# Pre-summed adjacency for the neighbour-count and mask units, with the bias-count units and bias matmul moved later in the first layer

A Trainium2 kernel in raw Bass, reviewed for correctness before it was run.

## The reference

~~~python
import numpy as np
import jax
import jax.numpy as jnp
def _softmax(x, axis=-1):
    return jax.nn.softmax(x, axis=axis)
def _gelu(x):
    return jax.nn.gelu(x, approximate=True)
def _silu(x):
    return jax.nn.silu(x)
def _sigmoid(x):
    return jax.nn.sigmoid(x)
def _layernorm(x, axis=-1, eps=1e-05):
    m = jnp.mean(x, axis=axis, keepdims=True)
    v = jnp.var(x, axis=axis, keepdims=True)
    return (x - m) / jnp.sqrt(v + eps)
def _scatter_add(tgt, idx, src, axis=0):
    return tgt.at[idx].add(src)
def _segment_sum(src, seg, n):
    return jax.ops.segment_sum(src, seg, n)
kernel_name = 'mk_gnn_preln_d2_gnn_r32_8db48f'
def setup_inputs(seed: int=0):
    np.random.seed(seed)
    _w = jnp.asarray
    def _rec_inputs():
        import jax
        import jax.numpy as jnp
        _gk = jax.random.key(seed)
        x = -6.415e-05 + 1 * jax.random.normal(jax.random.fold_in(_gk, 1), (625, 512), jnp.float32)
        src = jax.random.randint(jax.random.fold_in(_gk, 2), (10000,), 0, 625, jnp.int32)
        dst = jax.random.randint(jax.random.fold_in(_gk, 3), (10000,), 0, 625, jnp.int32)
        _o = jnp.argsort(dst, stable=True)
        src = src[_o]
        dst = dst[_o]
        edge_type_3 = jax.random.randint(jax.random.fold_in(_gk, 13), (10000,), 0, 3, jnp.int32)
        node_type_3 = jax.random.randint(jax.random.fold_in(_gk, 14), (625,), 0, 3, jnp.int32)
        return (x, src, dst, edge_type_3, node_type_3)
    x, src, dst, edge_type_3, node_type_3 = _rec_inputs()
    def _L0_gnn_setup():
        import jax, jax.numpy as jnp
        import numpy as np
        N_NODES = 625
        N_EDGES = 150000
        D_IN = 512
        D_OUT = 512
        N_REL = 3
        N_NT = 3
        key = jax.random.key(seed)
        ks = jax.random.split(key, 8)
        x = jax.random.normal(ks[0], (N_NODES, D_IN), dtype=jnp.float32)
        W_rel = jax.random.normal(ks[1], (N_REL, D_IN, D_OUT), dtype=jnp.float32) * 0.02
        b_rel = jnp.zeros((N_REL, D_OUT), dtype=jnp.float32)
        W_self = jax.random.normal(ks[2], (N_NT, D_IN, D_OUT), dtype=jnp.float32) * 0.02
        b_self = jnp.zeros((N_NT, D_OUT), dtype=jnp.float32)
        edge_src = jax.random.randint(ks[3], (N_EDGES,), 0, N_NODES, dtype=jnp.int32)
        edge_dst = jax.random.randint(ks[4], (N_EDGES,), 0, N_NODES, dtype=jnp.int32)
        edge_type = jax.random.randint(ks[5], (N_EDGES,), 0, N_REL, dtype=jnp.int32)
        node_type = jax.random.randint(ks[6], (N_NODES,), 0, N_NT, dtype=jnp.int32)
        return {'x': x, 'W_rel': W_rel, 'b_rel': b_rel, 'W_self': W_self, 'b_self': b_self, 'edge_src': edge_src, 'edge_dst': edge_dst, 'edge_type': edge_type, 'node_type': node_type}
    _L0_gnn_all = _L0_gnn_setup()
    _L0_gnn_in = {k: v for k, v in _L0_gnn_all.items() if k in ('W_rel', 'b_rel', 'W_self', 'b_self')}
    del _L0_gnn_all
    def _L1_gnn_setup():
        import jax, jax.numpy as jnp
        import numpy as np
        from math import sqrt
        N = 50000
        E = 25000
        D_EMB = 512
        DK = 64
        DV = 64
        HEADS = 8
        def _attention_message(Q, K, V, senders, receivers, n_nodes):
            scale = 1.0 / sqrt(Q.shape[-1])
            scores = jnp.einsum('ehd,ehd->eh', Q[receivers], K[senders]) * scale
            smax = jax.ops.segment_max(scores, receivers, num_segments=n_nodes)
            ex = jnp.exp(scores - smax[receivers])
            denom = jax.ops.segment_sum(ex, receivers, num_segments=n_nodes)
            att = ex / denom[receivers]
            out = jax.ops.segment_sum(att[:, :, None] * V[senders], receivers, num_segments=n_nodes)
            return (out, att)
        key = jax.random.key(seed)
        k1, k2, k3, k4 = jax.random.split(key, 4)
        x = jax.random.normal(k1, (N, D_EMB), dtype=jnp.float32)
        edge_index = jax.random.randint(k2, (2, E), 0, N, dtype=jnp.int64)
        out_qkv = (2 * DK + DV) * HEADS
        W_qkv = jax.random.normal(k3, (out_qkv, D_EMB), dtype=jnp.float32) / sqrt(D_EMB)
        b_qkv = jnp.zeros((out_qkv,), dtype=jnp.float32)
        W_ff = jax.random.normal(k4, (D_EMB, DV * HEADS), dtype=jnp.float32) / sqrt(DV * HEADS)
        b_ff = jnp.zeros((D_EMB,), dtype=jnp.float32)
        return {'x': x, 'edge_index': edge_index, 'W_qkv': W_qkv, 'b_qkv': b_qkv, 'W_ff': W_ff, 'b_ff': b_ff}
    _L1_gnn_all = _L1_gnn_setup()
    _L1_gnn_in = {k: v for k, v in _L1_gnn_all.items() if k in ('W_qkv', 'b_qkv', 'W_ff', 'b_ff')}
    del _L1_gnn_all
    return {'x': x, 'src': src, 'dst': dst, 'edge_type_3': edge_type_3, 'node_type_3': node_type_3, 'L0_gnn_W_rel': _L0_gnn_in['W_rel'], 'L0_gnn_b_rel': _L0_gnn_in['b_rel'], 'L0_gnn_W_self': _L0_gnn_in['W_self'], 'L0_gnn_b_self': _L0_gnn_in['b_self'], 'L1_gnn_W_qkv': _L1_gnn_in['W_qkv'], 'L1_gnn_b_qkv': _L1_gnn_in['b_qkv'], 'L1_gnn_W_ff': _L1_gnn_in['W_ff'], 'L1_gnn_b_ff': _L1_gnn_in['b_ff']}
def reference(x, src, dst, edge_type_3, node_type_3, L0_gnn_W_rel, L0_gnn_b_rel, L0_gnn_W_self, L0_gnn_b_self, L1_gnn_W_qkv, L1_gnn_b_qkv, L1_gnn_W_ff, L1_gnn_b_ff):
    import jax
    import jax.numpy as jnp
    def _L0_gnn_ref(x, W_rel, b_rel, W_self, b_self, edge_src, edge_dst, edge_type, node_type):
        import jax, jax.numpy as jnp
        import numpy as np
        N_NODES = 625
        N_EDGES = 150000
        D_IN = 512
        D_OUT = 512
        N_REL = 3
        N_NT = 3
        xr = jnp.einsum('nd,rde->rne', x, W_rel)
        msg = xr[edge_type, edge_src] + b_rel[edge_type]
        agg = jax.ops.segment_sum(msg, edge_dst, num_segments=N_NODES)
        xs = jnp.einsum('nd,tde->tne', x, W_self)
        h_self = xs[node_type, jnp.arange(N_NODES)] + b_self[node_type]
        return jax.nn.relu(h_self + agg)
    def _L1_gnn_ref(x, edge_index, W_qkv, b_qkv, W_ff, b_ff):
        import jax, jax.numpy as jnp
        import numpy as np
        from math import sqrt
        N = 50000
        E = 25000
        D_EMB = 512
        DK = 64
        DV = 64
        HEADS = 8
        def _attention_message(Q, K, V, senders, receivers, n_nodes):
            scale = 1.0 / sqrt(Q.shape[-1])
            scores = jnp.einsum('ehd,ehd->eh', Q[receivers], K[senders]) * scale
            smax = jax.ops.segment_max(scores, receivers, num_segments=n_nodes)
            ex = jnp.exp(scores - smax[receivers])
            denom = jax.ops.segment_sum(ex, receivers, num_segments=n_nodes)
            att = ex / denom[receivers]
            out = jax.ops.segment_sum(att[:, :, None] * V[senders], receivers, num_segments=n_nodes)
            return (out, att)
        n_nodes = x.shape[0]
        qkv = x @ W_qkv.T + b_qkv
        Q, K, V = jnp.split(qkv, [DK * HEADS, 2 * DK * HEADS], axis=-1)
        Q = Q.reshape(n_nodes, HEADS, DK)
        K = K.reshape(n_nodes, HEADS, DK)
        V = V.reshape(n_nodes, HEADS, DV)
        senders, receivers = (edge_index[0], edge_index[1])
        msg, _ = _attention_message(Q, K, V, senders, receivers, n_nodes)
        out = msg.reshape(n_nodes, HEADS * DV) @ W_ff.T + b_ff
        return out
    edge_index = jnp.stack([src, dst])
    h = jnp.maximum(_layernorm(x, axis=-1), 0.0)
    x = x + _L0_gnn_ref(h, L0_gnn_W_rel, L0_gnn_b_rel, L0_gnn_W_self, L0_gnn_b_self, src, dst, edge_type_3, node_type_3)
    h = jnp.maximum(_layernorm(x, axis=-1), 0.0)
    x = x + _L1_gnn_ref(h, edge_index, L1_gnn_W_qkv, L1_gnn_b_qkv, L1_gnn_W_ff, L1_gnn_b_ff)
    return x
_drawn_inputs = setup_inputs
def setup_inputs(seed=0):
    import zlib
    import numpy as np
    out = dict(_drawn_inputs(seed))
    spreads = {'L0_gnn_b_rel': (0.0, 0.1),
     'L0_gnn_b_self': (0.0, 0.1),
     'L1_gnn_b_qkv': (0.0, 0.1),
     'L1_gnn_b_ff': (0.0, 0.1)}
    factors = {}
    for name, (base, spread) in spreads.items():
        noise = np.random.default_rng([zlib.crc32(name.encode()), seed]).standard_normal(out[name].shape)
        drawn = base * np.exp(spread * noise) if base else spread * noise
        out[name] = jnp.asarray(drawn.astype(out[name].dtype))
    for name, factor in factors.items():
        out[name] = (out[name] * factor).astype(out[name].dtype)
    return out
~~~

## The kernel before

This version passed the check below.

Parts that the change does not touch are left out, as marked.

~~~python
from contextlib import ExitStack
import concourse.bass as bass
from concourse import mybir
F32 = mybir.dt.float32
F32R = mybir.dt.float32r
F16 = mybir.dt.float16
F8 = mybir.dt.float8e4
U32 = mybir.dt.uint32
I32 = mybir.dt.int32
ALU = mybir.AluOpType
ACT = mybir.ActivationFunctionType
AX = mybir.AxisListType
P = 128
BIG = 1.0e30
EPS = 1e-5
EXACT16 = 2048
def gnn_kernel(nc, x_d, src_d, dst_d, etype_d, ntype_d, wrel_d, brel_d, wself_d, bself_d,
               wqkv_d, bqkv_d, wff_d, bff_d, out_d):
    N, D = x_d.shape
    E = src_d.shape[0]
    R = wrel_d.shape[0]
    T = wself_d.shape[0]
    DK = 64
    H = D // DK
    KD = D // P
    NT = -(-N // P)
    NP = NT * P
    LAST = N - (NT - 1) * P
    EVEN = LAST // 16 * 16
    EL = 125
    EC = E // EL
    WIN = 32
    NW = NP // WIN
    G, F = 6, 1
    PIPE_FROM, PIPE_OVER = 8, 11
    HALF = NP // 2
    NK = N + N % 2
    KEY_COLS = (HALF, NK - HALF)
    SORTED = NT + T - 1
    SP = SORTED * P
    KEYS = NT * R * WIN
    SCALE = float(DK) ** -0.5
    BG = 32
    BROWS = 2 * BG + R + T
    NS, NPR = 3, 6
    assert (N, D, E, R, T) == (625, 512, 10000, 3, 3) and EC * EL == E
    with ExitStack() as ctx:
        def sb(name, shape, dt):
            return ctx.enter_context(nc.sbuf_tensor(name, shape, dt))
        def sem(name):
            return ctx.enter_context(nc.semaphore(name))
# ... lines 52 to 89 left out
        Z_BYTES = 2 * KD * NP * 4
        W_BYTES = 2 * KD * D * 4
        RAW_BYTES = KD * D * 4
        ctx.enter_context(nc.sbuf_tensor("arena", [P, 167936 // 4], F32))
# ... lines 94 to 104 left out
        zT = [place("zT_even", o_z0, [P, 2, KD, NP], F32R), place("zT_odd", o_z1, [P, 2, KD, NP], F32R)]
        h2T = place("h2T", o_z1, [P, 2, KD, NP], F32R)
        w_hl = [place(f"w_hl{i}", o_w + i * W_BYTES, [P, 2, KD, D], F32R) for i in range(2)]
        raw = [place(f"raw{i}", o_raw + i * RAW_BYTES, [P, KD, D], F32) for i in range(2)]
        h16 = place("h16", o_r4, [P, 2, NT, D], F16)
        adjT = place("adjT", o_r4 + 10240, [P, NT, R, NP], F16)
        adjT_res = place("adjT_res", o_r4 + 29440, [P, NT, R, NP], F8)
        key_hot = place("key_hot", o_r4 + 39040, [P, 2, G, KEYS], F16)
        row_hot = place("row_hot", o_r4 + 50560, [P, 2, G, P], F16)
        further_key = place("further_key", o_r4 + 53632, [P, F, KEYS], F16)
        further_row = place("further_row", o_r4 + 54592, [P, F, P], F16)
        iota = place("iota", o_r4 + 54848, [P, KEYS], F16)
        picked = place("picked", o_r4 + 55808, [P, 2, NW * G], F32)
        picked_row = place("picked_row", o_r4 + 61504, [P, NW * G], F16)
        pick = place("pick", o_r4 + 56768, [EC, NW, G], F32)
        pick_iota = place("pick_iota", o_r4 + 57248, [EC, NW, G], F32)
        tiles_i = place("tiles_i", o_r4 + 57728, [EC, 2, EL], I32)
        mcount = place("mcount", o_r4 + 39040, [P, 2, 512], F32)
        edges_f = place("edges_f", o_r4 + 58752, [EC, 3, EL], F32)
        below = place("below", o_r4 + 60256, [P, P], F32)
        ones = place("ones", o_r4 + 60768, [P, P], F32)
        bounds = place("bounds", o_r4 + 64000, [1, 3, 32], I32)
        bounds_f = place("bounds_f", o_r4 + 64384, [1, 4, 32], F32)
        tile_iota = place("tile_iota", o_r4 + 61280, [P, 8], F32)
        full = place("full", o_r4 + 61312, [P, NT], F32)
        above = place("above", o_r4 + 61344, [P, T, NT], F32)
        place_f = place("place_f", o_r4 + 61408, [P, NT, T], F32)
        place_n = place("place_n", o_r4 + 61472, [P, NT], F32)
        zero_rows = place("zero_rows", o_ss, [P, D], F32)
        mlog = place("mlog", o_r4 + 43136, [P, 2, 512], F32)
        self_sum = place("self_sum", o_ss, [P, NT, D], F32)
        in0 = place("in0", o_z0, [P, NT, D], F32)
        wqkvT = place("wqkvT", o_r4, [P, 2, KD, 3 * D], F32R)
        wffT = place("wffT", o_r4 + 49152, [P, 2, KD, D], F32R)
        q_st = place("q_st", o_z0, [P, H, NP], F32R)
        k_hi = place("k_hi", o_z0 + 20480, [P, H, NP], F32R)
        k_lo = place("k_lo", o_z0 + 40960, [P, H, NP], F32R)
        v_sb = place("v_sb", o_z0 + 61440, [P, NT, D], F32)
# ... lines 143 to 149 left out
        sorted_d = nc.dram_tensor("sorted_rows", [SP, D], F32, kind="Internal").ap()
        self_d = nc.dram_tensor("self_rows", [SP, D], F32, kind="Internal").ap()
        norm_hl = place("norm_hl", o_r4 + 35328, [P, 2, H, DK], F32R)
        banks = ctx.enter_context(nc.psum_tensor("banks", [P, 8, 512], F32))
# ... lines 154 to 185 left out
        s_self = sem("s_self")
        s_var = sem("s_var")
        s_factor = sem("s_factor")
        s_std = sem("s_std")
        s_y0 = sem("s_y0")
        s_y = sem("s_y")
        s_h16hi = sem("s_h16hi")
        s_whi = sem("s_whi")
        s_wlo = sem("s_wlo")
        s_unit = sem("s_unit")
        s_uhi = sem("s_uhi")
        s_ufree = sem("s_ufree")
        s_gemm = sem("s_gemm")
        s_acc = sem("s_acc")
        s_mc = sem("s_mc")
        s_ln = sem("s_ln")
        s_h16lo = sem("s_h16lo")
        s_mask = sem("s_mask")
        s_qk = sem("s_qk")
        s_qhi = sem("s_qhi")
        s_kcp = sem("s_kcp")
        s_kcl = sem("s_kcl")
        s_kcd = sem("s_kcd")
        s_sc = sem("s_sc")
        s_smax = sem("s_smax")
        s_exp = sem("s_exp")
        s_tr = sem("s_tr")
        s_pta = sem("s_pta")
        s_ptd = sem("s_ptd")
        s_pv = sem("s_pv")
        s_norm = sem("s_norm")
        s_rb = sem("s_rb")
        s_rsb = sem("s_rsb")
        s_msg = sem("s_msg")
        s_mhi = sem("s_mhi")
        s_mlo = sem("s_mlo")
        s_ff = sem("s_ff")
        s_xb = sem("s_xb")
        s_fin = sem("s_fin")
        s_out = [sem("s_out0"), sem("s_out1")]
        def z_units(r):
            return [("z", r, dt, half) for dt in range(KD) for half in range(2)]
        schedule = [("cnt", 0, 0), ("cnt", 1, 0)] + z_units(0) + z_units(1)
        for it in range(NT):
            schedule += [("gemm", 0, it), ("m", it, 0), ("m", it, 1)]
        schedule += z_units(2)
        wt_units = [("wt", g, kt) for g in range(3) for kt in range(KD)]
        for it in range(NT):
            schedule += [("gemm", 1, it)] + wt_units[3 * it:3 * it + 3]
        schedule += [("wt", 3, 0), ("wt", 3, 1)]
        for it in range(NT):
            schedule += [("gemm", 2, it), ("sum", it)]
            if it >= 2:
                schedule.append(("h2T", it - 2, 0))
            schedule.append(("ln", it))
            if it == 0:
                schedule += [("wt", 3, 2), ("wt", 3, 3)]
        schedule += [("v", 0, 0), ("v", 1, 0), ("h2T", 3, 0), ("v", 2, 0), ("h2T", 4, 0), ("v", 3, 0), ("v", 4, 0)]
        schedule += [("k", a, half) for a in range(KD) for half in range(2)]
        schedule += [("q", a, half) for a in range(KD) for half in range(2)]
        ring = [u for u in schedule if u[0] not in ("gemm", "sum", "ln")]
        number = {u: n for n, u in enumerate(ring)}
        def bank(u):
            return banks[:, 5 + number[u] % 3, :]
# ... lines 250 to 259 left out
        m_units = [u for u in ring if u[0] == "m"]
        def m_cols(part):
            return (0, 4 * P) if part == 0 else (4 * P, P)
        TURN, PV, RB, FF, FF_STEP = 3.2, 2.8, 10.8, 2.2, 0.3
# ... lines 264 to 271 left out
        for it in range(NT):
            msg_at = max(pv_at[(it + 1) * KD - 1], it * H + RB) + 0.1
            placed += [((it + 1) * H, "norm", it), (it * H + RB, "rb", it)]
            if it < NT - 1:
                placed += [(msg_at, "msg", it * KD + a) for a in range(KD)]
                placed += [(msg_at + FF + FF_STEP * kt, "ff", it * KD + kt) for kt in range(KD)]
                placed.append((msg_at + FF + FF_STEP * (KD - 1) + 0.1, "out", it))
            else:
                pair_at = [max(pv_at[it * KD + a // 2 * 2 + 1], it * H + RB) + 0.1 for a in range(KD)]
                placed += [(pair_at[a], "msg", it * KD + a) for a in range(KD)]
                placed += [(pair_at[-1] + FF_STEP * kt, "ff", it * KD + kt) for kt in range(KD)]
                placed.append((pair_at[-1] + FF_STEP * KD, "out", it))
        attention = [(kind, n) for _, kind, n in sorted(placed, key=lambda step: step[0])]
        KCOPY = [(a, hh) for a in range(KD) for hh in range(2)]
        KCOPY_DVE = [(a, 1) for a in range(KD - 2, KD)]
        KCOPY_POOL = [c for c in KCOPY if c not in KCOPY_DVE]
        def pv_place(it, a):
            return banks[:, 4, a * P:(a + 1) * P] if it < NT - 1 else banks[:, a, 0:P]
        def split_count(n):
            return 4 * min(n, KD) + 2 * max(n - KD, 0)
        WINDOW_CHUNKS, PICK, PICKED, BOUNDS, EDGE_KEYS, MASKS, BIASES = 3, 6, 7, 10, 11, 14, 16
        BIASES_IN = 9 * 16
        FILLS = 25
        b_raw = ybuf[0:BROWS, 0, :]
        block = ctx.enter_context(nc.Block())
        @block.sync
        def _(sp):
            sp.dma_start(edges_i[:, 1, :], dst_d.rearrange("(c p) -> c p", p=EL)).then_inc(s_dst, 16)
            sp.dma_start(edges_i[:, 0, :], src_d.rearrange("(c p) -> c p", p=EL)).then_inc(s_edges, 16)
            sp.wait_ge(s_fill, 2)
            sp.dma_start(xs[:, 0:NT - 1, :], x_d[0:(NT - 1) * P, :].rearrange("(t p) d -> p t d", p=P)
                         ).then_inc(s_x, 16)
            sp.dma_start(xs[0:EVEN, NT - 1, :], x_d[(NT - 1) * P:(NT - 1) * P + EVEN, :]).then_inc(s_x, 16)
            sp.dma_start(xs[EVEN:LAST, NT - 1, :], x_d[(NT - 1) * P + EVEN:N, :]).then_inc(s_x, 16)
            sp.wait_ge(s_x, 48)
            def self_weights(t):
                sp.dma_start(w_self[:, t * KD * D:(t + 1) * KD * D].rearrange("p (k n) -> p k n", k=KD),
                             wself_d[t].rearrange("(k p) n -> p k n", p=P)).then_inc(s_wself[t], 16)
            self_weights(0)
# ... lines 311 to 316 left out
            for q in range(R + 4):
# ... lines 318 to 323 left out
                elif q >= 2:
                    sp.wait_ge(s_unit, number[("wt", q - 2 - R, KD - 1)] + 1)
                if q < R:
                    w = wrel_d[q].rearrange("(k p) n -> p k n", p=P)
# ... lines 328 to 332 left out
            for it in range(NT):
                rows = P if it < NT - 1 else EVEN
                sp.wait_ge(s_fin, it + 1)
                sp.dma_start(out_d[it * P:it * P + rows, :], ybuf[0:rows, it % 2, :]).then_inc(s_out[it % 2], 16)
            it = NT - 1
            sp.dma_start(out_d[it * P + EVEN:N, :], ybuf[EVEN:LAST, it % 2, :]).then_inc(s_out[it % 2], 16)
# ... lines 339 to 341 left out
        def _(pool):
# ... lines 343 to 360 left out
            pool.wait_ge(s_fill, 4)
            nc.gpsimd.tensor_copy(ident16[:], ident[:]).then_inc(s_fill, 1)
            nc.gpsimd.tensor_copy(ident_r[:], ident[:]).then_inc(s_ident, 1)
            nc.gpsimd.memset(zero_rows[:], 0.0).then_inc(s_fill, 1)
# ... lines 365 to 372 left out
            nc.gpsimd.affine_select(out=below[:], in_=ones[:], compare_op=ALU.is_gt, fill=0.0, base=0,
                                    pattern=[[1, P]], channel_multiplier=-1).then_inc(s_fill, 1)
            nc.gpsimd.memset(sel6[:], 0.0).then_inc(s_fill, 1)
            nc.gpsimd.memset(mask6[:], 0.0).then_inc(s_fill, 1)
            nc.gpsimd.memset(eps_c[:], EPS).then_inc(s_fill, 1)
            pool.wait_ge(s_fill, 20)
            for r in range(R):
                nc.gpsimd.memset(sel6[:, r, r:BROWS:BG], 1.0).then_inc(s_fill, 1)
            def weights_lo(q, kt):
                pool.wait_ge(s_whi, q + 1)
                nc.gpsimd.tensor_tensor(w_hl[q % 2][:, 1, kt], raw[q % 2][:, kt],
                                        w_hl[q % 2][:, 0, kt].bitcast(F32), ALU.subtract).then_inc(s_wlo, 1)
            pool.wait_ge(s_place, 1)
            pool.wait_ge(s_zero, 16)
# ... lines 387 to 403 left out
            for n, u in enumerate(m_units):
                _, it, part = u
                c0, cn = m_cols(part)
                pool.wait_ge(s_ln, n + 1)
                pool.wait_ge(s_ufree, number[u] + 1)
                nc.gpsimd.tensor_tensor(mask_add[:, it, c0:c0 + cn], mask_add[:, it, c0:c0 + cn],
                                        mlog[:, n % 2, 0:cn], ALU.subtract).then_inc(s_mask, 1)
            for kt in range(KD):
                weights_lo(2, kt)
            for it in range(NT):
                pool.wait_ge(s_bias, BIASES_IN)
                pool.wait_ge(s_y, it + 1)
                nc.gpsimd.tensor_tensor(xs[:, it, :], xs[:, it, :], bff_rows[:], ALU.add).then_inc(s_xb, 1)
            pool.wait_ge(s_xb, NT)
            for n, (a, hh) in enumerate(KCOPY_POOL):
# ... lines 419 to 422 left out
                nc.gpsimd.tensor_copy(k_lo[other:other + 64, 2 * a + hh, 0:NK],
                                      k_lo[me:me + 64, 2 * a + hh, 0:NK].bitcast(F32)).then_inc(s_kcl, 1)
            pool.wait_ge(s_kcl, len(KCOPY_POOL))
            for n in range(NT * KD):
                it, a = divmod(n, KD)
# ... lines 428 to 431 left out
        def _(act):
            act.dma_start(edges_i[:, 2, :], etype_d.rearrange("(c p) -> c p", p=EL)).then_inc(s_edges, 16)
            act.wait_ge(s_fill, 1)
            act.dma_start(ntype_i[0:NT - 1, :], ntype_d[0:(NT - 1) * P].rearrange("(t p) -> t p", p=P)
# ... lines 436 to 443 left out
            def weights_hi(q):
                act.wait_ge(s_raw[q % 2], 16 * (q // 2 + 1))
                if q < 2:
                    act.wait_ge(s_pipe, len(pipe))
                else:
                    act.wait_ge(s_gemm, q - 1)
                nc.scalar.activation(w_hl[q % 2][:, 0], raw[q % 2][:], ACT.Copy).then_inc(s_whi, 1)
            def standard_deviation(layer, t0, t1, count):
                act.wait_ge(s_var, count)
                nc.scalar.activation(rstd[:, layer, t0:t1, 0], mv[:, layer, t0:t1, 1], ACT.Sqrt,
                                     bias=eps_c[:]).then_inc(s_std, 1)
            def store_window(w):
                act.wait_ge(s_slot, G * (w + 1))
                nc.scalar.activation(adjT[:, :, :, w * WIN:(w + 1) * WIN],
                                     banks[:, w % 2, 0:NT * R * WIN].rearrange("p (t r i) -> p t r i", t=NT, r=R),
                                     ACT.Copy).then_inc(s_adj, 1)
            act.wait_ge(s_fill, FILLS)
            nc.scalar.activation(warm[:, 0:1], eps_c[:], ACT.Sqrt)
# ... lines 462 to 477 left out
            def unit_part(u):
                kind = u[0]
                if kind not in ("z", "wt", "h2T", "q", "k"):
                    return
                act.wait_ge(s_unit, number[u] + 1)
                if kind == "h2T":
                    it = u[1]
# ... lines 485 to 494 left out
                elif kind == "wt":
                    _, g, kt = u
                    if u == ("wt", 0, 0):
                        act.wait_ge(s_mask, len(m_units))
                    to = wqkvT[:, 0, kt, g * D:(g + 1) * D] if g < 3 else wffT[:, 0, kt, :]
                    ins = nc.scalar.activation(to, bank(u), ACT.Copy)
# ... lines 501 to 523 left out
            for w in range(NW):
# ... lines 525 to 528 left out
                if w == 4:
                    act.wait_ge(s_bias, BIASES_IN)
                    nc.scalar.activation(bhl[:], b_raw, ACT.Copy).then_inc(s_bhi, 1)
                if 9 <= w < 9 + NT:
                    h16_hi(w - 9)
            weights_hi(0)
            n_ln = 0
            for u in schedule:
# ... lines 537 to 547 left out
                if u[0] == "ln":
# ... lines 549 to 551 left out
                    if it >= 2:
                        act.wait_ge(s_unit, number[("h2T", it - 2, 0)] + 1)
                    nc.scalar.activation(ybuf[:, it % 2, :], xs[:, it, :], ACT.Identity, bias=shift[:, 1, it:it + 1],
                                         scale=rstd[:, 1, it, 1:2]).then_inc(s_y, 1)
# ... lines 556 to 606 left out
        def _(dve):
# ... lines 608 to 642 left out
            nc.vector.scalar_tensor_tensor(out=edges_f[:, 0, :], in0=tiles_i[:, 0, :], scalar=-float(P),
                                           in1=edges_i[:, 0, :], op0=ALU.mult, op1=ALU.add).then_inc(s_keys, 1)
            nc.vector.tensor_scalar(edges_f[:, 1, :], edges_f[:, 1, :], 1.0, None, ALU.add).then_inc(s_keys, 1)
            dve.wait_ge(s_prep, 2)
            nc.vector.tensor_tensor(pick[:], pick_iota[:],
# ... lines 648 to 717 left out
            def hot_group(w):
                par = w % 2
                if w >= 2:
                    dve.wait_ge(s_slot, G * (w - 1))
                nc.vector.tensor_tensor(row_hot[:, par], iota[:, 0:P].unsqueeze(1).broadcast_to([P, G, P]),
                                        picked_row[:, w * G:(w + 1) * G].unsqueeze(2).broadcast_to([P, G, P]),
# ... lines 724 to 727 left out
            def all_groups():
                with dve.If(widest > G):
                    dve.wait_ge(s_adj, NW)
                    for w in range(NW):
                        lo = dve.value_load(bounds[0:1, 0, w:w + 1], min_val=0, max_val=EC)
# ... lines 733 to 741 left out
                        counts = banks[:, w % 2, 0:KEYS].rearrange("p (t r i) -> p t r i", t=NT, r=R)
                        nc.vector.tensor_copy(adjT[:, :, :, w * WIN:(w + 1) * WIN], counts).then_inc(s_copied, 1)
                        dve.wait_ge(s_copied, w + 1)
                        nc.vector.tensor_tensor(
                            adjT_res[:, :, :, w * WIN:(w + 1) * WIN], counts, adjT[:, :, :, w * WIN:(w + 1) * WIN],
                            ALU.subtract, saturate=False).then_inc(s_stored, 1)
                nc.vector.engine_nop().then_inc(s_whole, 1)
            def unit_part(u):
                kind = u[0]
                b = bank(u)
                dve.wait_ge(s_unit, number[u] + 1)
                if u in act_done:
                    dve.wait_ge(s_uhi, act_done[u])
                if kind == "h2T":
                    it = u[1]
                    nc.vector.scalar_tensor_tensor(
                        out=h2T[:, 1, :, it * P:(it + 1) * P], in0=b.rearrange("p (k i) -> p k i", k=KD), scalar=0.0,
                        in1=h2T[:, 0, :, it * P:(it + 1) * P].bitcast(F32), op0=ALU.max, op1=ALU.subtract
                    ).then_inc(s_ufree, 1)
                elif kind == "cnt":
                    half = u[1]
# ... lines 763 to 765 left out
                    nc.vector.tensor_tensor(cnt6[lo_rows, cols], b[lo_rows, 0:HALF],
                                            cnt6[lo_rows, cols].bitcast(F32), ALU.subtract).then_inc(s_ufree, 1)
                elif kind == "z":
                    _, r, dt, half = u
                    cols = slice(half * HALF, (half + 1) * HALF)
                    nc.vector.tensor_tensor(zT[r % 2][:, 1, dt, cols], b[:, 0:HALF],
                                            zT[r % 2][:, 0, dt, cols].bitcast(F32), ALU.subtract
                                            ).then_inc(s_ufree, 1)
                elif kind == "wt":
                    _, g, kt = u
                    to = (lambda part: wqkvT[:, part, kt, g * D:(g + 1) * D]) if g < 3 else \
                         (lambda part: wffT[:, part, kt, :])
                    nc.vector.tensor_tensor(to(1), b, to(0).bitcast(F32), ALU.subtract).then_inc(s_ufree, 1)
                elif kind == "m":
                    _, it, part = u
# ... lines 781 to 786 left out
                    nc.vector.tensor_scalar(mask_add[:, it, c0:c0 + cn], b[:, 0:cn], 0.0, BIG,
                                            ALU.is_equal, ALU.mult).then_inc(s_ufree, 1)
                elif kind == "v":
                    jt = u[1]
                    dve.wait_ge(s_bias, BIASES_IN)
                    nc.vector.tensor_tensor(v_sb[:, jt, :], b, bv_rows[:], ALU.add).then_inc(s_ufree, 1)
                elif kind == "q":
                    nc.vector.engine_nop().then_inc(s_ufree, 1)
                    if u[2] == 1 and u[1] < KD - 1:
                        split_q(u[1])
                else:
                    nc.vector.engine_nop().then_inc(s_ufree, 1)
                    if u[2] == 1:
                        split_k(u[1])
# ... lines 801 to 847 left out
            for w in range(NW):
                if w == 3:
                    dve.wait_ge(s_keys, EDGE_KEYS)
                    widest = dve.value_load(bounds[0:1, 2, NW:NW + 1], min_val=1, max_val=EC)
                if w < NW - 2:
                    hot_group(w + 2)
                if w == 4:
                    masks()
                if w == 8:
                    biases()
                if w == 10:
                    dve.wait_ge(s_bhi, 1)
                    nc.vector.tensor_tensor(bhl[BG:BG + R + T, :], b_raw[BG:BG + R + T, :],
                                            bhl[BG:BG + R + T, :].bitcast(F32), ALU.subtract).then_inc(s_blo, 1)
            all_groups()
            for u in schedule:
                if u[0] == "sum":
                    it = u[1]
                    dve.wait_ge(s_self, 16 * NT)
                    dve.wait_ge(s_acc, it + 1)
                    chain(nc.vector.tensor_tensor(self_sum[:, it, :], banks[:, it, :], self_sum[:, it, :],
                                                  ALU.add))
                    chain(nc.vector.scalar_tensor_tensor(out=xs[:, it, :], in0=self_sum[:, it, :], scalar=0.0,
                                                         in1=xs[:, it, :], op0=ALU.max, op1=ALU.add))
                    statistics(1, it).then_inc(s_var, 1)
                elif u[0] == "ln":
                    it = u[1]
                    dve.wait_ge(s_std, 2 + it)
                    factors(1, it, it + 1)
                elif u[0] != "gemm":
                    unit_part(u)
            for step in attention:
                kind, n = step
                if kind == "smax":
                    it, h = divmod(n, H)
# ... lines 883 to 931 left out
        def _(pe):
            mm = nc.tensor.matmul
            PASSES = ((0, 0), (0, 1), (1, 0))
# ... lines 935 to 941 left out
            mm(banks[0:EC, 3, 64:64 + NW], win_c[:, 2:3].broadcast_to([NW, EC]), ident[0:NW, 0:NW], start=True,
               stop=True, skip_group_check=True).then_inc(s_prep, 1)
            pe.wait_ge(s_keys, PICK)
            for k in range(2):
# ... lines 946 to 961 left out
            def first_chunks(w):
                if w >= 2:
                    pe.wait_ge(s_adj, w - 1)
                for k in range(G):
                    pe.wait_ge(s_hot, w * G + k + 1)
                    mm(banks[:, w % 2, 0:KEYS], row_hot[:, w % 2, k, :], key_hot[:, w % 2, k, :],
                       start=(k == 0), stop=True, skip_group_check=True).then_inc(s_slot, 1)
            first_chunks(0)
            pe.wait_ge(s_type, 1 + T)
# ... lines 971 to 978 left out
            def all_chunks():
                with pe.If(widest > G):
                    pe.wait_ge(s_adj, NW)
                    for w in range(NW):
                        count = pe.value_load(bounds[0:1, 2, w:w + 1], min_val=1, max_val=EC)
# ... lines 984 to 987 left out
                        with pe.Fori(0, count, F):
                            pe.wait_ge(s_further, pe.snap(filled, min_val=1, max_val=1 << 20))
                            pe.reg_add(filled, filled, F)
                            for k in range(F):
                                mm(banks[:, w % 2, 0:KEYS], further_row[:, k, :], further_key[:, k, :],
                                   start=False, stop=True, skip_group_check=True).then_inc(s_taken, 1)
                        mm(banks[:, w % 2, 500:501], ident16[:], ident16[:, 0:1], start=False, stop=True,
                           skip_group_check=True).then_inc(s_again, 1)
            def pipe_unit(u):
                kind, t = u
                n = pipe_no[u]
                if n >= 3:
                    pe.wait_ge(s_pcopy, n - 2)
                if kind == "turn":
                    pe.wait_ge(s_hs[0 if t < 2 else 1], 16)
                    for kt in range(KD):
                        ins = nc.tensor.transpose(pipe_bank(u)[:, kt * P:(kt + 1) * P], hs[:, t, kt * P:(kt + 1) * P],
                                                  ident[:])
                else:
                    pe.wait_ge(s_wself[min(t, T - 1)], 16)
                    pe.wait_ge(s_pcopy, pipe_no[("turn", t)] + 1)
                    for kt in range(KD):
                        ins = mm(pipe_bank(u), hsT[:, t % 4, kt, :], w_self[:, bass.ds(offsets[t] + kt * D, D)],
                                 start=(kt == 0), stop=(kt == KD - 1))
                ins.then_inc(s_pipe, 1)
            def take_bank(u):
                if number[u] == 0:
                    pe.wait_ge(s_keys, BIASES)
                if number[u] >= 3:
                    pe.wait_ge(s_ufree, number[u] - 2)
            def unit(u):
                kind = u[0]
                take_bank(u)
                b = bank(u)
                if kind == "h2T":
                    it = u[1]
                    pe.wait_ge(s_y, it + 1)
                    rows = ybuf[:, it % 2, :]
                    for kt in range(KD):
                        ins = nc.tensor.transpose(b[:, kt * P:(kt + 1) * P], rows[:, kt * P:(kt + 1) * P], ident[:])
                elif kind == "cnt":
                    half = u[1]
                    cols = slice(half * HALF, (half + 1) * HALF)
                    if half == 0:
                        pe.wait_ge(s_adj, NW)
                        pe.wait_ge(s_whole, 1)
                        pe.wait_ge(s_keys, MASKS)
                        pe.wait_ge(s_fill, FILLS)
                    for it in range(NT):
                        a, z = max(it * P, half * HALF), min((it + 1) * P, (half + 1) * HALF)
                        if a < z:
                            mm(b[0:BROWS, a - half * HALF:z - half * HALF], mask6[:, it, :],
                               ident16[:, a - it * P:z - it * P], start=(a == half * HALF), stop=False,
                               skip_group_check=True)
                    with pe.If(widest > EXACT16 // EL):
                        for r in range(R):
                            for jt in range(NT):
                                mm(b[0:BROWS, 0:HALF], sel6[:, r, :], adjT_res[:, jt, r, cols], start=False,
                                   stop=False, skip_group_check=True)
                    for r in range(R):
                        for jt in range(NT):
                            ins = mm(b[0:BROWS, 0:HALF], sel6[:, r, :], adjT[:, jt, r, cols], start=False,
                                     stop=(r == R - 1 and jt == NT - 1), skip_group_check=True)
                elif kind == "z":
                    _, r, dt, half = u
                    cols = slice(half * HALF, (half + 1) * HALF)
                    if (r, dt, half) == (0, 0, 0):
                        pe.wait_ge(s_h16lo, NT)
                    feats = slice(dt * P, (dt + 1) * P)
                    pairs = [(p, jt) for jt in range(NT) for p in range(2)]
                    def add(adj, pick, start, stop):
                        for n, (p, jt) in enumerate(pick):
                            ins = mm(b[:, 0:HALF], h16[:, p, jt, feats], adj[:, jt, r, cols],
                                     start=(start and n == 0), stop=(stop and n == len(pick) - 1),
                                     skip_group_check=True)
                        return ins
                    add(adjT, pairs[:-1], True, False)
                    with pe.If(widest > EXACT16 // EL):
                        add(adjT_res, pairs, False, False)
                    ins = add(adjT, pairs[-1:], False, True)
                elif kind == "m":
                    _, it, part = u
                    tiles = range(4) if part == 0 else range(4, NT)
                    items = [(r, jt) for jt in tiles for r in range(R)]
                    def add(adj, pick, start, stop):
                        for n, (r, jt) in enumerate(pick):
                            rows = (jt - tiles[0]) * P
                            ins = mm(b[:, rows:rows + P], adj[:, jt, r, it * P:(it + 1) * P], ident16[:],
                                     start=(start and n == 0), stop=(stop and n == len(pick) - 1),
                                     skip_group_check=True)
                        return ins
                    add(adjT, items[:-1], True, False)
                    with pe.If(widest > EXACT16 // EL):
                        add(adjT_res, items, False, False)
                    ins = add(adjT, items[-1:], False, True)
                elif kind == "wt":
                    _, g, kt = u
                    q = R + g
                    pe.wait_ge(s_raw[q % 2], 16 * (q // 2 + 1))
                    for o in range(4):
                        ins = nc.tensor.transpose(b[:, o * P:(o + 1) * P], raw[q % 2][:, o, kt * P:(kt + 1) * P],
                                                  ident[:])
                elif kind in ("q", "k"):
                    _, a, half = u
                    o = (0 if kind == "q" else D) + a * P
                    cn = KEY_COLS[half] if kind == "k" else HALF
                    if u == ("k", 0, 0):
                        pe.wait_ge(s_ufree, number[("h2T", NT - 1, 0)] + 1)
                    n = 0
                    for kt in range(KD):
# ... lines 1098 to 1102 left out
                else:
                    pe.wait_ge(s_ufree, number[("h2T", u[1], 0)] + 1)
                    ins = gemm(b, h2T, u[1], wqkvT, 2 * D, D)
                ins.then_inc(s_unit, 1)
            def gemm(to, lhs, it, weights, c0, cn, start=True):
                n = 0
                for kt in range(KD):
# ... lines 1110 to 1126 left out
                if w == 6:
                    pe.wait_ge(s_bias, BIASES_IN)
                    nc.tensor.transpose(banks[:, 5, 0:3 * KD], bqkv_r[:], ident[0:3 * KD, 0:3 * KD]
                                        ).then_inc(s_prep, 1)
            all_chunks()
            for u in schedule:
                if u[0] in ("sum", "ln"):
                    continue
                if u[0] != "gemm":
                    unit(u)
                    continue
                _, r, it = u
                if it == 0:
                    pe.wait_ge(s_wlo, KD * (r + 1))
                    pe.wait_ge(s_ufree, number[("z", r, KD - 1, 1)] + 1)
                if r == 0:
                    if it == 0:
                        pe.wait_ge(s_blo, 1)
                    mm(banks[:, it, :], cnt6[:, it * P:(it + 1) * P], bhl[:], start=True, stop=False,
                       skip_group_check=True)
                ins = gemm(banks[:, it, :], zT[r % 2], it, w_hl[r % 2], 0, D, start=False)
                if r == R - 1:
                    ins.then_inc(s_acc, 1)
                elif it == NT - 1:
                    ins.then_inc(s_gemm, 1)
            for step in attention:
                kind, n = step
                if kind == "score":
                    it, h = divmod(n, H)
                    if n < H and n % 2 == 0:
                        pe.wait_ge(s_qk, split_count(KD + n // 2 + 1))
                        pe.wait_ge(s_qhi, 2 * (n // 2 + 1))
                    if n == 0:
                        pe.wait_ge(s_kcp, 2 * KD)
                        pe.wait_ge(s_kcl, len(KCOPY_POOL))
                        pe.wait_ge(s_kcd, len(KCOPY_DVE))
                    if n >= 2:
                        pe.wait_ge(s_smax, n - 1)
# ... lines 1165 to 1170 left out
                elif kind == "turn":
                    pe.wait_ge(s_exp, (4 * n + 3) // NT + 1)
                    if n == 0:
                        pe.wait_ge(s_ufree, len(ring))
                    if n >= 2:
                        pe.wait_ge(s_pta if n % 2 == 0 else s_ptd, n // 2)
                    for i in range(4):
                        h, jt = divmod(4 * n + i, NT)
# ... lines 1179 to 1226 left out
INPUTS = ["x", "src", "dst", "edge_type_3", "node_type_3", "L0_gnn_W_rel", "L0_gnn_b_rel", "L0_gnn_W_self",
          "L0_gnn_b_self", "L1_gnn_W_qkv", "L1_gnn_b_qkv", "L1_gnn_W_ff", "L1_gnn_b_ff"]
def kernel(**inputs):
# ... lines 1230 to 1234 left out
    for name in INPUTS:
        a = np.ascontiguousarray(inputs[name])
        arrays[f"in_{name}_dram"] = a
        args.append(nc.dram_tensor(f"in_{name}_dram", a.shape, mybir.dt.from_np(a.dtype), kind="ExternalInput").ap())
    shape = inputs["x"].shape
    args.append(nc.dram_tensor("out_0_dram", shape, F32, kind="ExternalOutput").ap())
# ... lines 1241 to 1244 left out
~~~

## The change

The change cuts TensorE work in the first layer's count (`cnt`) and attention-mask (`m`) units. VectorE now adds the f16 adjacency counts over relations into `rel_sum` and over source tiles into `src_sum`, spread over the first sixteen `z` units. TensorE then needs one matmul per source tile in `m` and one per relation in `cnt`, and keeps the long form for windows whose counts may exceed f16's exact range. To give the sums time, the `cnt` units move behind the `m` units, and the bias product joins the accumulation at relation 1 instead of opening it at relation 0.

~~~diff
--- before.py
+++ after.py
@@ -119,8 +119,10 @@
         pick = place("pick", o_r4 + 56768, [EC, NW, G], F32)
         pick_iota = place("pick_iota", o_r4 + 57248, [EC, NW, G], F32)
         tiles_i = place("tiles_i", o_r4 + 57728, [EC, 2, EL], I32)
         mcount = place("mcount", o_r4 + 39040, [P, 2, 512], F32)
+        rel_sum = place("rel_sum", o_r4 + 47360, [P, NT, NP], F16)
+        src_sum = place("src_sum", o_r4 + 53760, [P, R, NP], F16)
         edges_f = place("edges_f", o_r4 + 58752, [EC, 3, EL], F32)
         below = place("below", o_r4 + 60256, [P, P], F32)
         ones = place("ones", o_r4 + 60768, [P, P], F32)
         bounds = place("bounds", o_r4 + 64000, [1, 3, 32], I32)
@@ -197,8 +199,10 @@
         s_ufree = sem("s_ufree")
         s_gemm = sem("s_gemm")
         s_acc = sem("s_acc")
         s_mc = sem("s_mc")
+        s_rsum = sem("s_rsum")
+        s_ssum = sem("s_ssum")
         s_ln = sem("s_ln")
         s_h16lo = sem("s_h16lo")
         s_mask = sem("s_mask")
         s_qk = sem("s_qk")
@@ -224,12 +228,12 @@
         s_fin = sem("s_fin")
         s_out = [sem("s_out0"), sem("s_out1")]
         def z_units(r):
             return [("z", r, dt, half) for dt in range(KD) for half in range(2)]
-        schedule = [("cnt", 0, 0), ("cnt", 1, 0)] + z_units(0) + z_units(1)
+        schedule = z_units(0) + z_units(1)
         for it in range(NT):
             schedule += [("gemm", 0, it), ("m", it, 0), ("m", it, 1)]
-        schedule += z_units(2)
+        schedule += [("cnt", 0, 0), ("cnt", 1, 0)] + z_units(2)
         wt_units = [("wt", g, kt) for g in range(3) for kt in range(KD)]
         for it in range(NT):
             schedule += [("gemm", 1, it)] + wt_units[3 * it:3 * it + 3]
         schedule += [("wt", 3, 0), ("wt", 3, 1)]
@@ -291,8 +295,9 @@
             return 4 * min(n, KD) + 2 * max(n - KD, 0)
         WINDOW_CHUNKS, PICK, PICKED, BOUNDS, EDGE_KEYS, MASKS, BIASES = 3, 6, 7, 10, 11, 14, 16
         BIASES_IN = 9 * 16
         FILLS = 25
+        RSUMS, SSUMS = NT * (R - 1), R * (NT - 1)
         b_raw = ybuf[0:BROWS, 0, :]
         block = ctx.enter_context(nc.Block())
         @block.sync
         def _(sp):
@@ -859,9 +864,36 @@
                     dve.wait_ge(s_bhi, 1)
                     nc.vector.tensor_tensor(bhl[BG:BG + R + T, :], b_raw[BG:BG + R + T, :],
                                             bhl[BG:BG + R + T, :].bitcast(F32), ALU.subtract).then_inc(s_blo, 1)
             all_groups()
+            def relation_sum(n):
+                jt, step = divmod(n, R - 1)
+                if step:
+                    dve.wait_ge(s_rsum, n)
+                nc.vector.tensor_tensor(rel_sum[:, jt, :], adjT[:, jt, 0, :] if step == 0 else rel_sum[:, jt, :],
+                                        adjT[:, jt, step + 1, :], ALU.add).then_inc(s_rsum, 1)
+            def source_sum(n):
+                r, step = divmod(n, NT - 1)
+                if step:
+                    dve.wait_ge(s_ssum, n)
+                nc.vector.tensor_tensor(src_sum[:, r, :], adjT[:, 0, r, :] if step == 0 else src_sum[:, r, :],
+                                        adjT[:, step + 1, r, :], ALU.add).then_inc(s_ssum, 1)
+            def sums_beside(u):
+                n = z_units(0).index(u) if u[1] == 0 else KD * 2 + z_units(1).index(u)
+                if n == 0:
+                    dve.wait_ge(s_slot, G * NW)
+                    dve.wait_ge(s_adj, NW)
+                if n < RSUMS // 2:
+                    relation_sum(2 * n)
+                    relation_sum(2 * n + 1)
+                elif n - RSUMS // 2 < SSUMS:
+                    source_sum(n - RSUMS // 2)
+                if n == 4 * KD - 1:
+                    for m in range(n - RSUMS // 2 + 1, SSUMS):
+                        source_sum(m)
             for u in schedule:
+                if u[0] == "z" and u[1] < 2:
+                    sums_beside(u)
                 if u[0] == "sum":
                     it = u[1]
                     dve.wait_ge(s_self, 16 * NT)
                     dve.wait_ge(s_acc, it + 1)
@@ -1011,8 +1043,10 @@
                                  start=(kt == 0), stop=(kt == KD - 1))
                 ins.then_inc(s_pipe, 1)
             def take_bank(u):
                 if number[u] == 0:
+                    pe.wait_ge(s_adj, NW)
+                    pe.wait_ge(s_whole, 1)
                     pe.wait_ge(s_keys, BIASES)
                 if number[u] >= 3:
                     pe.wait_ge(s_ufree, number[u] - 2)
             def unit(u):
@@ -1028,10 +1062,9 @@
                 elif kind == "cnt":
                     half = u[1]
                     cols = slice(half * HALF, (half + 1) * HALF)
                     if half == 0:
-                        pe.wait_ge(s_adj, NW)
-                        pe.wait_ge(s_whole, 1)
+                        pe.wait_ge(s_ssum, SSUMS)
                         pe.wait_ge(s_keys, MASKS)
                         pe.wait_ge(s_fill, FILLS)
                     for it in range(NT):
                         a, z = max(it * P, half * HALF), min((it + 1) * P, (half + 1) * HALF)
@@ -1041,14 +1074,19 @@
                                skip_group_check=True)
                     with pe.If(widest > EXACT16 // EL):
                         for r in range(R):
                             for jt in range(NT):
-                                mm(b[0:BROWS, 0:HALF], sel6[:, r, :], adjT_res[:, jt, r, cols], start=False,
-                                   stop=False, skip_group_check=True)
-                    for r in range(R):
-                        for jt in range(NT):
-                            ins = mm(b[0:BROWS, 0:HALF], sel6[:, r, :], adjT[:, jt, r, cols], start=False,
-                                     stop=(r == R - 1 and jt == NT - 1), skip_group_check=True)
+                                for part in (adjT_res, adjT):
+                                    ins = mm(b[0:BROWS, 0:HALF], sel6[:, r, :], part[:, jt, r, cols], start=False,
+                                             stop=(part is adjT and r == R - 1 and jt == NT - 1),
+                                             skip_group_check=True)
+                        ins.then_inc(s_unit, 1)
+                    with pe.Else():
+                        for r in range(R):
+                            ins = mm(b[0:BROWS, 0:HALF], sel6[:, r, :], src_sum[:, r, cols], start=False,
+                                     stop=(r == R - 1), skip_group_check=True)
+                        ins.then_inc(s_unit, 1)
+                    return
                 elif kind == "z":
                     _, r, dt, half = u
                     cols = slice(half * HALF, (half + 1) * HALF)
                     if (r, dt, half) == (0, 0, 0):
@@ -1068,19 +1106,25 @@
                 elif kind == "m":
                     _, it, part = u
                     tiles = range(4) if part == 0 else range(4, NT)
                     items = [(r, jt) for jt in tiles for r in range(R)]
-                    def add(adj, pick, start, stop):
-                        for n, (r, jt) in enumerate(pick):
+                    if u == m_units[0]:
+                        pe.wait_ge(s_rsum, RSUMS)
+                    with pe.If(widest > EXACT16 // EL):
+                        for adj in (adjT, adjT_res):
+                            for n, (r, jt) in enumerate(items):
+                                rows = (jt - tiles[0]) * P
+                                ins = mm(b[:, rows:rows + P], adj[:, jt, r, it * P:(it + 1) * P], ident16[:],
+                                         start=(adj is adjT and n == 0),
+                                         stop=(adj is adjT_res and n == len(items) - 1), skip_group_check=True)
+                        ins.then_inc(s_unit, 1)
+                    with pe.Else():
+                        for jt in tiles:
                             rows = (jt - tiles[0]) * P
-                            ins = mm(b[:, rows:rows + P], adj[:, jt, r, it * P:(it + 1) * P], ident16[:],
-                                     start=(start and n == 0), stop=(stop and n == len(pick) - 1),
-                                     skip_group_check=True)
-                        return ins
-                    add(adjT, items[:-1], True, False)
-                    with pe.If(widest > EXACT16 // EL):
-                        add(adjT_res, items, False, False)
-                    ins = add(adjT, items[-1:], False, True)
+                            ins = mm(b[:, rows:rows + P], rel_sum[:, jt, it * P:(it + 1) * P], ident16[:],
+                                     start=(jt == tiles[0]), stop=(jt == tiles[-1]), skip_group_check=True)
+                        ins.then_inc(s_unit, 1)
+                    return
                 elif kind == "wt":
                     _, g, kt = u
                     q = R + g
                     pe.wait_ge(s_raw[q % 2], 16 * (q // 2 + 1))
@@ -1138,14 +1182,15 @@
                 _, r, it = u
                 if it == 0:
                     pe.wait_ge(s_wlo, KD * (r + 1))
                     pe.wait_ge(s_ufree, number[("z", r, KD - 1, 1)] + 1)
-                if r == 0:
+                if r == 1:
                     if it == 0:
                         pe.wait_ge(s_blo, 1)
-                    mm(banks[:, it, :], cnt6[:, it * P:(it + 1) * P], bhl[:], start=True, stop=False,
+                        pe.wait_ge(s_ufree, number[("cnt", 1, 0)] + 1)
+                    mm(banks[:, it, :], cnt6[:, it * P:(it + 1) * P], bhl[:], start=False, stop=False,
                        skip_group_check=True)
-                ins = gemm(banks[:, it, :], zT[r % 2], it, w_hl[r % 2], 0, D, start=False)
+                ins = gemm(banks[:, it, :], zT[r % 2], it, w_hl[r % 2], 0, D, start=(r == 0))
                 if r == R - 1:
                     ins.then_inc(s_acc, 1)
                 elif it == NT - 1:
                     ins.then_inc(s_gemm, 1)
~~~

## The check

The check is the build for the chip, then a run in the instruction-level simulator with its race detector on. The run must end, and the outputs must be finite and agree with the reference within bounds. The ways it can end:

A. it passes
B. a data race: two accesses to the same memory (SBUF, PSUM or DRAM) that nothing orders, a PSUM bank conflict among them
C. a semaphore race: a wait that different increments can meet, or an increment or clear that is not ordered with a wait and can change what the wait sees
D. deadlock or hang: instructions wait on each other for ever, whether the build finds the cycle, the simulator stops, or the run times out
E. NaN or inf turns up in an output or on the way
F. wrong values: finite, but they differ from the reference by more than the check allows
G. a read of memory that was never written or still holds another tile's data, or an access out of bounds
H. the build refuses the kernel: no space, an operand or instruction that the hardware rules do not allow, or a check of the builder such as low-precision accumulation
I. the chip stops the program with an error

## The review, before the run

**Overlaid storage (highest risk).** `rel_sum` takes 5·640·2 = 6400 bytes at o_r4+47360..53760. `src_sum` takes 3840 bytes, to 57600.
- They lie over the tail of `key_hot` (to 50560), `row_hot`, `further_key`, `further_row`, `iota`, `picked`, `pick` and part of `pick_iota`. `mlog` ends at 47232 and `tiles_i` starts at 57728, so neither is touched.
- PE's last read of the hot tiles is covered by `dve.wait_ge(s_slot, G * NW)`: 120 increments, six per window over 20 windows. Each hot write fed one of those matmuls through `s_hot`, so the VectorE writes and `iota`/`picked` reads are ordered too.
- The `further_*` path runs only for `widest > G`. Windows hold about 512 edges and seven chunks need at least 627, so these inputs should not take it. `all_groups()` precedes the sums anyway.
- Later tenants are `wqkvT` and `wffT`. ACT and DVE write them after `s_unit` for a `wt` unit, which follows all `m` and `cnt` matmuls in PE order. PE waited for every sum before those, so DVE's `adjT` reads are also finished.

**`adjT` into the sums.** ACT's stores are covered by `dve.wait_ge(s_adj, NW)`. The rewrite inside `all_groups` is closed by its own `s_copied` waits.

**Sum counts.** RSUMS = 10 and SSUMS = 12.
- n = 0..4 issues relation sums 0..9; n = 5..15 issues source sums 0..10; the tail at n = 15 issues `range(11, 12)`. All 22 are issued once, in order.
- The read-after-write on VectorE needs a semaphore, as the Trainium skill's "VectorE: DVE Perf Modes" says. `wait_ge(s_rsum, n)` and `wait_ge(s_ssum, n)` give it exactly.

**Deadlock.** The first `m` needs ten relation sums, issued before DVE handles z(0,2,0). `cnt` needs twelve source sums, issued before DVE handles z(1,3,1). Neither sum waits on a later PE unit. `number`, `bank` and the waits shown follow the new ring. `s_unit` rises once in either branch, and the early `return` avoids a second increment.

**Moved waits.** `s_adj` and `s_whole` now stand in `take_bank` for unit 0, z(0,0,0), the first reader of `adjT`. `m` now uses `ident16` before the `s_fill` wait in `cnt`. ACT waits for `FILLS` before its stores, so `s_adj` carries that ordering; Pool's `s_fill` wait ahead of `s_wlo` does as well.

**PSUM.** Relation 0 opens each bank with `start=(r == 0)` on a full 512-column matmul. The bias matmul at relation 1 uses `start=False` and adds.
- In `m`, only the first tile starts. The skill's "PSUM — Partial Sum Buffer" says that clears the whole bank's bits, so later tiles overwrite their own columns. Part 1 has one tile with start and stop.
- In `cnt`, the mask matmuls open the bank and the three `src_sum` matmuls accumulate.
- Banks 0–1 are free after `s_adj`/`s_whole`. Ring reuse still waits on `s_ufree` three units back.

**Bias operands.** `cnt6` is guarded by `number[("cnt", 1, 0)] + 1` and `bhl` by `s_blo`, both before relation 1. They now live until gemm(1,4), beside `wt` units that fill o_r4+0..49152. `sel6` and `mask6` also live past the `m` units. Their allocations are not shown. The visible tenants leave no room for `cnt6` in the 49152 bytes `wqkvT` takes, and `wffT` starts only after gemm(1,4).

**Values.** `rel_sum[:, jt, ...]` against identity gives the same transposed block as summing over r; `sel6` times `src_sum` gives the same count. The short form runs for at most 16 chunks, 2000 edges, below 2048, so f16 sums are exact. All columns are written.

**Build.** Shapes and f16 operands match. `pe.Else()` is new in the visible code.

Least trust: the longer lives of `cnt6`, `bhl`, `sel6` and `mask6`, then `pe.Else()`.

A 82%, B 5%, C 1%, D 2%, E 1%, F 3%, G 1%, H 4%, I 1%.
Forecast: A.

## The result

The version passed the check. It also gave the right result on a Trainium2 chip.

## An earlier try

An earlier version of this change failed with a data race:

~~~text
RaceCondition: Single-core race (core 0)
READ(adjT_60) without proper synchronization with prior op WRITE(adjT_60) which is Activation instruction #59, but this READ is only synchronized with Activation instructions through #57.
Prior Instruction I-476 : ACT Activation wait:S[s_slot]>=114 out=[dt.float16@adjT_60_set+576:[[9600, 128], [640, 15], [1, 32]]] in=[dt.float32@banks_set:[[4096, 128], [1, 480]], 0, 1, 0] func=ActivationFunctionType.Copy  update:S[s_adj]++1
Current Instruction I-2136 : DVE TensorTensor wait:S[s_slot]>=120 out=[dt.float16@rel_sum_73_set:[[3200, 128], [1, 640]]] in=[dt.float16@adjT_60_set:[[9600, 128], [1, 640]], dt.float16@adjT_60_set+640:[[9600, 128], [1, 640]]] op=AluOpType.add  update:S[s_rsum]++1
~~~

From that version to this one:

~~~diff
--- before.py
+++ after.py
@@ -875,18 +875,19 @@
                 r, step = divmod(n, NT - 1)
                 if step:
                     dve.wait_ge(s_ssum, n)
                 nc.vector.tensor_tensor(src_sum[:, r, :], adjT[:, 0, r, :] if step == 0 else src_sum[:, r, :],
                                         adjT[:, step + 1, r, :], ALU.add).then_inc(s_ssum, 1)
             def sums_beside(u):
                 n = z_units(0).index(u) if u[1] == 0 else KD * 2 + z_units(1).index(u)
                 if n == 0:
                     dve.wait_ge(s_slot, G * NW)
+                    dve.wait_ge(s_adj, NW)
                 if n < RSUMS // 2:
                     relation_sum(2 * n)
                     relation_sum(2 * n + 1)
                 elif n - RSUMS // 2 < SSUMS:
                     source_sum(n - RSUMS // 2)
                 if n == 4 * KD - 1:
                     for m in range(n - RSUMS // 2 + 1, SSUMS):
                         source_sum(m)
             for u in schedule:
~~~

## Which parts matter

Each of these was run through the same check:

- the change without its part at lines 1032 to 1050 (from `pe.wait_ge(s_adj, NW)`) of the kernel before: passed the check
- the change without its part at lines 1072 to 1147 (from `def add(adj, pick, start, stop):`) of the kernel before: read memory that it had not written, or went out of bounds ("RuntimeError: Attempt to read data for sbuf tensor cnt6 (id: 21) accessed memory that's uninitialized")

## Why

The check passed, and the chip gave the right result. Three of the places below are decided by runs. The others, apart from what the last paragraph leaves open, are closed by reading the printed code.

**The sums' read of `adjT`.** ACT writes `adjT` in `store_window`, one window of 32 columns at a time. Each relation or source sum reads a full 640-column row, so it needs all 20 windows. The order comes from `dve.wait_ge(s_adj, NW)` in `sums_beside`.

The earlier try lacked that line and raced. Its `s_slot` wait of 120 shows only that PE finished the matmuls. PE's `pe.wait_ge(s_adj, w - 1)` at w = 19 asks for 18 stores, so `s_slot` carries windows 0 to 17 and no more. The flagged write waits for `s_slot` 114 = 6·19 and starts at column 576 = 18·32, which is window 18. The other `dve.wait_ge(s_adj, NW)` stands inside `dve.If(widest > G)` and orders nothing when that branch is skipped.

`s_slot` does cover the other hazard, the reuse of the hot tiles' bytes that `rel_sum` and `src_sum` overlie. The `s_adj` wait carries that order as well, since the store of window 19 itself waits for `s_slot` 120.

**`cnt` moved behind `m`, bias moved to relation 1.** The first move needs the second. With the `m` and gemm edits left out, the bias matmul stays at relation 0, ahead of the `cnt` units, and the run stops on uninitialised `cnt6`.

In the full change, `cnt` units 26 and 27 precede `z_units(2)` and gemm(1, 0). The line `pe.wait_ge(s_ufree, number[("cnt", 1, 0)] + 1)` asks for 28. `take_bank` of the last relation-2 unit, number 35, has already asked for 33, so the order would hold without that line by this count (not run).

**PSUM flags.** Relation 0 opens each bank with `start=(r == 0)`, and the bias then adds with `start=False`. A bias matmul left at `start=True` would discard relation 0's sum, because a first matmul overwrites, as the Trainium skill's "PSUM — Partial Sum Buffer" says (not run).

**First reader of `adjT` on PE.** That is now z(0,0,0), so the `s_adj` and `s_whole` waits moved into `take_bank`. Leaving them in `cnt` alone would let PE read `adjT` with only the 18 stores that `first_chunks` waited for ordered before it, as far as the printed waits show (not run).

**The `cnt` rewrite.** With it left out, the check also passes. The 15-matmul form in the new position gives acceptable values, and the check found nothing else that depends on PE's `s_ssum` wait. By that run, nothing but `src_sum` can need the wait.

**Exactness.** The short form runs for at most 2048 // 125 = 16 chunks, 2000 edges, inside f16's exact integers.

**Not settled.** A window holds about 512 edges, and a `widest` above 16 needs at least 1877 in one window. The long branches of `m` and `cnt` were therefore almost certainly not executed. No run shows `m` reverted alone, and the allocations of `cnt6`, `bhl`, `sel6` and `mask6` are left out, so their longer lives rest on the pass.

## On a chip

This version was run on a Trainium2 chip and gave the right result, so little is open for edges like these. By the code's own counts, edges dense enough to take the branches under `widest > EXACT16 // EL` remain untested in both places, as far as anything shown tells.

## The review in hindsight

The forecast was right. The step that decided it is the line "ACT's stores are covered by `dve.wait_ge(s_adj, NW)`", and the earlier try shows that this one wait separates a race from a pass.

The review gave it a single sentence. It did not work out why `s_slot` at 120 is not enough, namely that it carries only 18 of the 20 stores. It also did not note that the similar wait in `all_groups` sits inside a branch.

Its least trust went to the longer lives of `cnt6`, `bhl`, `sel6` and `mask6`, and to `pe.Else()`; none of them failed. It checked that `cnt6` is guarded before relation 1, which is the dependence the run with the `m` and gemm edits left out exposed. It did not say outright that the schedule move needs the bias move.

## What to carry to other kernels

When a new instruction reads a buffer, check which wait orders it behind the last write, by every engine that writes there, of the bytes it reads. A semaphore from a stage on another engine than the one that stores carries only the stores that engine had waited for, directly or through other waits, so count them. A wait inside a conditional block orders nothing when the block is skipped. When a producer moves later in a schedule, check that every consumer still comes after it; a consumer left ahead can read memory not yet written.
